# A change to a kernel

A Trainium2 kernel in raw Bass. Each change is traced through the code before it is run; then its result is given, and at the end why.

## The inputs

The reference program's inputs, by name, type and shape:

~~~text
L0_attn_x: float32 [2, 2048, 256]
L0_attn_W_attn: float32 [256, 768]
L0_attn_b_attn: float32 [768]
L0_attn_W_proj: float32 [256, 256]
L0_attn_b_proj: float32 [256]
L0_attn_omega: float32 [16, 128]
L0_ffn_Wg: float32 [4, 256]
L0_ffn_bg: float32 [4]
L0_ffn_Wi: float32 [1024, 256]
L0_ffn_Wo: float32 [256, 1024]
L0_ffn_A: float32 [4, 4, 256]
L0_ffn_B: float32 [4, 1024, 4]
L0_c: float32 [2, 256]
L0_wmod: float32 [256, 1536]
~~~

## The kernel

This version passes the check below. Parts that the changes do not touch are left out, as marked.

~~~python
from contextlib import ExitStack
import concourse.bass as bass
from concourse import mybir
P = 128
B, SEQ, C = 2, 2048, 256
H, DH, M = 16, 16, 128
F, E, R = 1024, 4, 4
T = 512
NT = T // P
KT = C // P
FT = F // P
NB = B * SEQ // T
BLOCKS_PER_ROW = SEQ // T
PAIRS = H // 2
GROUP = 4
GROUPS = H // GROUP
VA = P // GROUP
PAIR_ROWS = 2 * DH
XROWS = 3 * PAIR_ROWS + 4
LORA = E * R
LROWS = 96
LOGIT_ROW = 96
EPS_LN = 1e-5
EPS_DEN = 1e-6 * M
Q_SCALE = DH ** -0.5
TILES = 6
RUN = TILES // 2
RING = 3
PAD = -3.0e38
AHEAD = {0: 1, 1: 1, 2: 2, 3: 1, 5: 1, 6: 1, 7: 1, 8: 1, 9: 2, 10: 1}
assert sum(AHEAD.values()) == 2 * TILES
HALF = PAIRS // 2
def qk_columns(j):
# ... lines 34 to 40 stand in the diff
F32 = mybir.dt.float32
F32R = mybir.dt.float32r
CONSTS = {"ident": P, "causal": P, "headsum": VA, "prio": E, "expert": 2}
class Signal:
    def __init__(self, sem, per):
        self.sem, self.per = sem, per
    def at(self, n, c):
# ... lines 48 to 55 stand in the diff
            return ctx.enter_context(nc.sbuf_tensor(name, shape, dt))
        def sig(name, per=0):
            return Signal(ctx.enter_context(nc.semaphore(name)), per)
        const = sb("const", [P, sum(CONSTS.values())])
# ... lines 60 to 63 left out
        ident, causal, headsum, prio, expert = (cols[name] for name in CONSTS)
        wa_r, wa_l = sb("wa_r", [P, KT, 3 * C], F32R), sb("wa_l", [P, KT, 3 * C], F32R)
        wi_r, wi_l = sb("wi_r", [P, KT, F], F32R), sb("wi_l", [P, KT, F], F32R)
        wo_r, wo_l = sb("wo_r", [P, FT, C], F32R), sb("wo_l", [P, FT, C], F32R)
        wp_ga = sb("wp_ga", [P, B, KT, C])
        low_t = sb("low_t", [P, KT, P])
        lora_w, lora_d = sb("lora_w", [LROWS, F], F32R), sb("lora_d", [LROWS, F], F32R)
        omega_x = sb("omega_x", [XROWS, 2 * M], F32R)
        qk_bias = sb("qk_bias", [P, 4])
# ... lines 73 to 81 left out
        cT, sT = sb("cT", [P, KT, B]), sb("sT", [P, KT, B])
# ... lines 83 to 89 left out
        norm_r, norm_l = sb("norm_r", [P, T], F32R), sb("norm_l", [P, T], F32R)
        xq = sb("xq", [XROWS, 2, HALF, 2, T], F32R)
        v_ones = sb("v_ones", [P, NT, H, VA])
        phq = sb("phq", [P, 2, GROUP, T])
        phkT = sb("phkT", [P, 2, 2, T])
        am_phk = sb("am_phk", [P, 3, GROUP, T])
        am = am_phk[:, 0]
        prod_sb = sb("prod_sb", [P, NT, 2, P])
        s_sb = sb("s_sb", [P, NT, P])
        oT_sb = s_sb
        state = sb("state", [P, 2, GROUPS, P])
        den, rden = sb("den", [P, NT, GROUP]), sb("rden", [P, NT, GROUP])
# ... lines 102 to 108 stand in the diff
        wsum, w1 = sb("wsum", [P, NT]), sb("w1", [P, NT])
        pair_q = [phq[:, i // 2, 2 * (i % 2):2 * (i % 2) + 2] for i in range(4)]
# ... lines 111 to 113 left out
        g, rho = phq[:, 1], am[:, 3]
        yT = phkT[:, 0]
        y = tg[:].rearrange("p b (t c) -> p (b t) c", t=2)
        g_r, g_l = qk_r[:, 0:3], qk_l[:, 0:3]
        r2, lg = am[:, 0:2], am[:, 2]
        low = am_phk[0:LROWS, 2, 0]
        h_f = am_phk[:, 1, 0:2]
        flat = lambda ap: ap.rearrange("p a t -> p (a t)")
        wmod_raw = [[flat(phq[:, 0])[:, 2 * k * C:2 * (k + 1) * C] for k in range(KT)],
# ... lines 123 to 136 stand in the diff
        ring = [bank(f"ring{i}") for i in range(4)]
        pa = [bank("pa0"), bank("pa1")]
        prod = ctx.enter_context(nc.psum_tensor("prod", [P, NT, 2, P], F32))
        pb = [prod[:, 2 * b:2 * b + 2].rearrange("p c k m -> p (c k m)") for b in range(2)]
        turn = ring[RING][:].rearrange("p (c m) -> p c m", c=NT)
# ... lines 142 to 151 stand in the diff
        ld_cond, ld_x, ld_const = sig("ld_cond"), [sig("ld_x0"), sig("ld_x1")], sig("ld_const")
# ... lines 153 to 166 stand in the diff
        hT_ps, hT_r, hT_parts = sig("hT_ps", 2), sig("hT_r", 4), sig("hT_parts", 2)
        qk_ps, sq_ready = sig("qk_ps", 4), sig("sq_ready", 4)
        qk_split = sig("qk_split", 4)
# ... lines 170 to 174 left out
        v_ps, v_done = sig("v_ps", 2), sig("v_done", 2)
        proj_ps, exp_done = sig("proj_ps", PAIRS * TILES), sig("exp_done", PAIRS * TILES)
# ... lines 177 to 193 left out
        z1_ps, r1_done, z2_ps = sig("z1_ps", FT), sig("r1_done", FT), sig("z2_ps", FT)
        r2_done, g_sum, g_high, g_low = (sig(name, FT) for name in ("r2_done", "g_sum", "g_high", "g_low"))
        wo_mm, wo_first, fin = sig("wo_mm", FT), sig("wo_first", 1), sig("fin", 2)
# ... lines 197 to 199 left out
        out_rows = out.rearrange("b (n t p) c -> (b n) p t c", p=P, t=NT)
        def block_rows(rows, n):
# ... lines 202 to 209 stand in the diff
        @block.sync
        def _(sp):
            def load(signal, *pairs):
# ... lines 213 to 240 stand in the diff
            sp.sem_inc(scaled.sem, scaled.per)
            def send(n, j):
                wait(sp, qk_split, n, j + 1)
                for part, src in enumerate((qk_r, qk_l)):
                    sp.dma_start(parts_out[part, j // 2, :, j % 2], src[:, j, :].bitcast(F32)).then_inc(qk_out[j // 2].sem, 16)
            def send_norms(n, half):
                for part, src in enumerate((norm_r, norm_l)):
                    for kind in range(2):
                        row = (2 * half + kind) * VA
                        sp.dma_start(norms_out[half, part, :, :, kind].rearrange("a i t -> (a i) t"),
                                     src[row:row + 2 * GROUP, :].bitcast(F32)).then_inc(norm_out[half].sem, 16)
            def fetch_qk(n, half, pairs, signal):
                wait(sp, qk_out[half], n, qk_out[half].per)
# ... lines 254 to 257 left out
            def fetch_norms(n, half, pairs, signal):
                wait(sp, norm_out[half], n, norm_out[half].per)
# ... lines 260 to 263 left out
            def first_front():
                send(0, 0)
                send(0, 1)
                wait(sp, norm_split, 0, 1)
# ... lines 268 to 272 left out
                wait(sp, norm_split, 0, 2)
# ... lines 274 to 278 left out
            def next_front(n):
# ... lines 280 to 284 left out
                wait(sp, norm_split, n, 2)
# ... lines 286 to 290 left out
            def load_xr(n):
                wait(sp, read_ps, n, GROUPS - 1)
                sp.dma_start(xr[:], block_rows(x_rows, n)).then_inc(xr_loaded.sem, 16)
            def ffn_stores(n):
                dst = block_rows(out_rows, n)
                for b in range(2):
                    wait(sp, fin, n, b + 1)
                    sp.dma_start(dst[:, 2 * b:2 * b + 2, :],
                                 tg[:, b, :].rearrange("p (t c) -> p t c", t=2)).then_inc(out_done.sem, 16)
            first_front()
            sp.wait_ge(wp_done.sem, B)
            sp.sem_inc(tok_free.sem, 1)
            with sp.Fori(0, NB - 1) as i:
                wait(sp, tok_free, i, 1)
                sp.dma_start(tok[:], block_rows(x_rows, i + 1)).then_inc(x_loaded.sem, 16)
# ... lines 306 to 310 left out
            wait(sp, out_done, NB, out_done.per)
        @block.tensor
        def _(pe):
# ... lines 314 to 317 left out
            def setup_mods(step):
                pe.wait_ge(ld_mod[step].sem, 16 * KT)
# ... lines 320 to 329 left out
                mm.then_inc(mods_ps.sem, 1)
            def setup_gate(q):
# ... lines 332 to 336 left out
                mm.then_inc(gates_ps.sem, 1)
            def transpose1(n, after=None):
                for ready in hn_ready:
                    wait(pe, ready, n, ready.per)
                for k in range(KT):
                    if after is not None:
                        wait(pe, exp_done, after, PAIRS * TILES - RING + k + 1)
# ... lines 344 to 367 left out
            def values(n, halves=range(2)):
                for t in (2 * b + c for b in halves for c in range(2)):
                    dst = pb[t // 2][:, t % 2 * C:(t % 2 + 1) * C]
                    tt = slice(t * P, (t + 1) * P)
                    for k in range(KT):
                        mm = split3(dst, h_r[:, k, tt], h_l[:, k, tt],
# ... lines 374 to 408 stand in the diff
                        wait(pe, moved[0], n, moved[0].per)
# ... lines 410 to 418 stand in the diff
                        wait(pe, exp_done, n, tile - RING + 1)
                    if k < 4:
                        mm = pe.matmul(dst[:], omega_x[:, k // 2 * M:(k // 2 + 1) * M], xq[:, p // HALF, p % HALF, k % 2, :],
                                       start=True, stop=True)
                    else:
                        for c in range(2):
                            t = (2 * (k - 4) + c) * P
                            mm = pe.matmul(dst[:, c * 2 * M:(c + 1) * 2 * M], xq[:, p // HALF, p % HALF, 1, t:t + P], omega_x[:],
                                           start=True, stop=True)
                    mm.then_inc(proj_ps.sem, 1)
            def scores(n, q, a):
                if q:
                    wait(pe, exp_done, n, q * TILES + 2 * a + 2)
                if q == 0:
                    wait(pe, exp_done, n, 2 * TILES)
# ... lines 434 to 442 left out
            def products(n, gr):
                if gr == 0:
                    wait(pe, v_done, n, 2)
                wait(pe, am_done, n, GROUP * (gr + 1))
                wait(pe, exp_done, n, 2 * TILES * (gr + 1))
# ... lines 448 to 462 left out
            def state_reads(n, gr):
                wait(pe, s_step, n, (NT + 1) * (gr + 1))
                for c in range(NT):
                    for j in range(GROUP):
                        rows = slice(j * VA, (j + 1) * VA)
                        mm = pe.matmul(turn[rows, c, :], s_sb[:, c, rows], query(2 * gr + j // 2)[:, j % 2, c * P:(c + 1) * P],
                                       start=True, stop=True)
                mm.then_inc(read_ps.sem, 1)
            def out_transpose(n, gr):
                wait(pe, oT_added, n, gr + 1)
                for c in range(NT):
                    mm = pe.transpose(turn[:, c, :], oT_sb[:, c, :], ident)
                mm.then_inc(o_ps.sem, 1)
            def attend(n, front_next):
# ... lines 477 to 483 stand in the diff
                features(n, 2, second)
                scores(n, 1, 1)
                features(n, 3, first)
                products(n, 0)
                features(n, 3, second)
# ... lines 489 to 491 left out
                features(n, 4, first)
                scores(n, 3, 0)
                features(n, 4, second)
# ... lines 495 to 533 left out
            def projection(n, front_next):
                if front_next:
                    wait(pe, qk_split, n + 1, 2)
# ... lines 537 to 556 left out
            def ffn_head(n, front_next):
                if front_next:
                    wait(pe, qk_split, n + 1, 4)
# ... lines 560 to 581 left out
                rows = slice(LOGIT_ROW, LOGIT_ROW + E)
# ... lines 583 to 603 left out
            def experts(n, front_next):
                tile = 0
                if front_next:
                    wait(pe, v_done, n + 1, 2)
# ... lines 608 to 653 left out
            pe.wait_ge(ld_mod[1].sem, 16 * KT)
            setup_gate(0)
            norms(0, 1)
# ... lines 657 to 687 stand in the diff
                    qk(n + 1, 3, [0])
                y_transpose(n, 1)
                projection(n, front_next)
                if front_next:
                    qk(n + 1, 3, [1])
                    values(n + 1)
# ... lines 694 to 698 left out
            attend(NB - 1, False)
            after_attend(NB - 1, False)
# ... lines 701 to 707 stand in the diff
                qk = slice(0, 2 * C)
                for k in range(KT):
                    act.activation(wa_r[:, k, qk], wa_raw[k][:, qk], ACT.Copy, scale=Q_SCALE).then_inc(wa_high.sem, 1)
            def setup_values():
                v = slice(2 * C, 3 * C)
                for k in range(KT):
                    act.activation(wa_r[:, k, v], wa_raw[k][:, v], ACT.Copy).then_inc(wa_high.sem, 1)
            def setup_bias():
                act.wait_ge(ld_qkb.sem, 16)
                act.activation(qk_bias[:], qk_bias[:], ACT.Copy, scale=Q_SCALE).then_inc(set_act.sem, 1)
            def setup_gate(q):
                act.wait_ge(gates_ps.sem, q + 1)
                act.activation((ga_rows, gb_rows)[q], pb[q].rearrange("p (b c) -> p b c", b=B),
                               ACT.Copy).then_inc(gates_sb.sem, 1)
# ... lines 722 to 726 left out
            def front_hT(n):
                wait(act, mod1_set, n, 1)
                for k in range(KT):
                    wait(act, hT_ps, n, k + 1)
                    for dst in (h_f, h_r):
                        act.activation(dst[:, k, :], ring[k][:], ACT.Identity, bias=mod1_now[:, KT + k:KT + k + 1],
                                       scale=mod1_now[:, k:k + 1]).then_inc(hT_r.sem, 1)
            def front_qk(n, j):
                wait(act, qk_ps, n, j + 1)
                col = j % 2 * 2 + j // 2
                act.activation(qk_r[:, j, :], qk_bank[j][:], ACT.Identity, bias=qk_bias[:, col:col + 1])
                act.activation(qk_sq[:, j, :], qk_bank[j][:], ACT.Square,
                               bias=qk_bias[:, col:col + 1]).then_inc(sq_ready.sem, 1)
            def front_norm(n, half):
                wait(act, norm_mm, n, half + 1)
                rows = slice(2 * half * VA, 2 * (half + 1) * VA)
                act.activation(norm_r[rows], norm_bank[half][rows], ACT.Copy).then_inc(norm_full.sem, 1)
# ... lines 744 to 764 stand in the diff
                        c = 2 * (k - 4) * P
                        dst = am_phk[:, 1 + slot, 2 * (q % 2):2 * (q % 2) + 2, c:c + 2 * P]\
                            .rearrange("p a (c m) -> p c a m", c=2)
                        src = bank_of[:].rearrange("p (c a m) -> p c a m", c=2, a=2)
                    else:
                        dst = (query(q)[:, k // 2, :], phkT[:, q % 2, k // 2, :])[k % 2]
                        src = bank_of[:]
                    act.activation(dst, src, ACT.Exp).then_inc(exp_done.sem, 1)
            def attend(n, front_next):
                def copy(gr):
                    wait(act, prod_ps, n, 2 * gr + 1)
                    if gr:
                        wait(act, oT_added, n, gr)
                    act.activation(prod_sb[:, 0:2].rearrange("p c k m -> p (c k m)"), pb[0],
                                   ACT.Copy).then_inc(copied[0].sem, 1)
# ... lines 780 to 783 left out
                act.wait_ge(wp_done.sem, B)
# ... lines 785 to 797 left out
            def y_copy(n):
                for k in range(KT):
                    wait(act, yT_ps, n, k + 1)
                    act.activation(yT[:, k, :], y_bank[k], ACT.Copy).then_inc(yT_done.sem, 1)
            def ffn(n, front_next):
# ... lines 803 to 813 left out
                for k in range(KT):
                    wait(act, h2_full[k], n, 1)
                    act.activation(h_r[:, k, :], h_f[:, k, :], ACT.Copy).then_inc(h2_r.sem, 1)
# ... lines 817 to 819 left out
                act.activation(lg, ring[2][:], ACT.Copy).then_inc(lg_done.sem, 1)
                act.activation(low.bitcast(F32R), ring[2][0:LROWS, :], ACT.Copy).then_inc(low_high.sem, 1)
# ... lines 822 to 824 left out
                for f in range(FT + 3):
# ... lines 826 to 830 left out
                    if f == 0:
                        wait(act, rho_ps, n, 1)
                        act.activation(rho, pa[1][:], ACT.Copy).then_inc(rho_done.sem, 1)
                    if front_next and f > 0:
                        for _ in range(AHEAD.get(f, 0) + (AHEAD[0] if f == 1 else 0)):
                            features(n + 1, tile // TILES, [tile % TILES])
                            tile += 1
                    if 1 <= f <= FT:
# ... lines 839 to 845 left out
                        act.activation(g_r[:, k % 3, :], g[:, k % 4, :], ACT.Copy).then_inc(g_high.sem, 1)
            setup()
# ... lines 848 to 853 stand in the diff
            front_norm(0, 0)
            front_qk(0, 3)
# ... lines 856 to 869 stand in the diff
                    front_qk(n + 1, 1)
                    front_qk(n + 1, 2)
# ... lines 872 to 881 left out
        def _(dve):
# ... lines 883 to 888 left out
                return step
            def setup_constants():
# ... lines 891 to 897 stand in the diff
                dve.wait_ge(set_act.sem, 1)
                step(dve.tensor_scalar(ex[:, 0, 0:KT * B], s_col, 1.0, None, ALU.add))
                step(dve.reciprocal(exo[:, 0, 0:KT * B], ex[:, 0, 0:KT * B]))
                step(dve.tensor_tensor(s_col, c_col, exo[:, 0, 0:KT * B], ALU.mult))
# ... lines 902 to 904 left out
            def setup_mods(step):
                dve.wait_ge(mods_ps.sem, step + 1)
                mods = (pa[0], ring[0])[step][:, 0:8 * B].rearrange("p (m b) -> p b m", b=B)[:, :, 4 * step:4 * step + 4]
                dst = (mod1, mod2)[step][:, :, (0, 2 * C)[step]:]
                mod_step(dve.tensor_scalar(dst[:, :, 0:KT], mods[:, :, 0:KT], 1.0, None, ALU.add))
                mod_step(dve.tensor_copy(dst[:, :, KT:2 * KT], mods[:, :, KT:2 * KT]))
                if step == 0:
# ... lines 912 to 918 stand in the diff
                                  ALU.subtract).then_inc(om_done.sem, 1)
            def setup_wa(cols):
                for k in range(KT):
                    dve.wait_ge(wa_high.sem, (k if cols == 0 else KT + k) + 1)
                    w = slice(0, 2 * C) if cols == 0 else slice(2 * C, 3 * C)
                    if cols == 0:
                        dve.scalar_tensor_tensor(wa_l[:, k, w], wa_raw[k][:, w], Q_SCALE, wa_r[:, k, w].bitcast(F32),
                                                 ALU.mult, ALU.subtract).then_inc(wa_low.sem, 1)
                    else:
                        dve.tensor_tensor(wa_l[:, k, w], wa_raw[k][:, w], wa_r[:, k, w].bitcast(F32),
                                          ALU.subtract).then_inc(wa_low.sem, 1)
# ... lines 930 to 940 left out
            def normalize_apply(n, src, pool, ready):
                wait(dve, pool, n, 1)
                for t in range(NT // 2):
                    dve.tensor_scalar(tok[:, t, :], src[:, t, :], mv[:, t, 0:1], rstd[:, t:t + 1],
                                      ALU.subtract, ALU.mult).then_inc(ready.sem, 1)
# ... lines 946 to 962 left out
            def split_h(n, rounded, per, parts, ks=range(KT)):
                for k in ks:
                    wait(dve, rounded, n, per * (k + 1))
                    dve.tensor_tensor(h_l[:, k, :], h_f[:, k, :], h_r[:, k, :].bitcast(F32),
                                      ALU.subtract).then_inc(parts.sem, 1)
            def split_qk(n, j):
                wait(dve, sq_ready, n, j + 1)
                col = j % 2 * 2 + j // 2
                dve.scalar_tensor_tensor(qk_l[:, j, :], qk_bank[j][:], qk_bias[:, col:col + 1],
                                         qk_r[:, j, :].bitcast(F32), ALU.add, ALU.subtract).then_inc(qk_split.sem, 1)
            def split_norm(n, half):
                wait(dve, norm_full, n, half + 1)
                rows = slice(2 * half * VA, 2 * (half + 1) * VA)
                dve.tensor_tensor(norm_l[rows], norm_bank[half][rows], norm_r[rows].bitcast(F32),
                                  ALU.subtract).then_inc(norm_split.sem, 1)
            def split_norms(n):
                wait(dve, norm_full, n, 2)
                dve.tensor_tensor(norm_l[:], norm_bank[1][:], norm_r[:].bitcast(F32),
                                  ALU.subtract).then_inc(norm_split.sem, 2)
            def values(n, halves=range(2)):
                for b in halves:
                    wait(dve, v_ps, n, b + 1)
                    dve.tensor_tensor(v_ones[:, 2 * b:2 * b + 2, :, 0:DH],
# ... lines 986 to 1008 stand in the diff
                dve.tensor_tensor(am[:, 2 * (q % 2) + a, :].rearrange("p (c t) -> p c t", c=NT),
                                  score_bank(q, a)[:].rearrange("p (c t) -> p c t", c=NT),
                                  over_tiles(causal, NT), ALU.min).then_inc(am_done.sem, 1)
            def advance_state(n, gr):
# ... lines 1013 to 1017 left out
                dve.tensor_copy(s_sb[:, 0, :], start).then_inc(s_step.sem, 1)
                for c in range(NT):
                    wait(dve, s_step, n, c0 + c + 1)
                    after = s_sb[:, c + 1, :] if c + 1 < NT else state[:, 1, gr, :]
                    dve.tensor_tensor(after, s_sb[:, c, :], turn[:, c, :], ALU.add).then_inc(s_step.sem, 1)
            def add_reads(n, gr):
                wait(dve, read_ps, n, gr + 1)
                dve.tensor_tensor(oT_sb[:], prod_sb[:, :, 0, :], turn, ALU.add).then_inc(oT_added.sem, 1)
            def divide(n, gr):
# ... lines 1027 to 1030 left out
                dve.tensor_scalar(den[:], o[:, :, :, DH], EPS_DEN, None, ALU.add).then_inc(y_step.sem, 1)
# ... lines 1032 to 1038 left out
            def attend(n, front_next):
                def copy(gr):
                    wait(dve, prod_ps, n, 2 * gr + 2)
                    if gr:
                        wait(dve, oT_added, n, gr)
                    dve.tensor_copy(prod_sb[:, 2:4].rearrange("p c k m -> p (c k m)"), pb[1])\
                        .then_inc(copied[1].sem, 1)
# ... lines 1046 to 1086 left out
            def residual(n):
                wait(dve, xr_biased, n, 1)
                for b in range(2):
                    wait(dve, prj_ps, n, b + 1)
                    two = xr[:, 2 * b:2 * b + 2, :].rearrange("p t c -> p (t c)")
                    dve.tensor_tensor(two, pa[b][:], two, ALU.add).then_inc(x2_step.sem, 1)
# ... lines 1093 to 1103 left out
            def normalize_third(n):
                wait(dve, ln2_pool, n, 3)
                dve.tensor_scalar(tok[:, 2, :], xr[:, 2, :], mv[:, 2, 0:1], rstd[:, 2:3],
                                  ALU.subtract, ALU.mult).then_inc(h2n_vec.sem, 1)
# ... lines 1108 to 1149 left out
            def ratio(n):
# ... lines 1151 to 1153 left out
                dve.tensor_reduce(wsum[:], exo[:, :, 0:E], AX.X, ALU.add).then_inc(rt.sem, 1)
            def mask_low(n, front_next):
# ... lines 1156 to 1160 left out
                dve.tensor_tensor(low_both, low, pa[1][0:LROWS], ALU.mult).then_inc(low_masked.sem, 1)
            def experts(n):
                wait(dve, rho_done, n, 1)
                for f in range(FT + 1):
# ... lines 1165 to 1168 left out
                    if f >= 1:
                        k = f - 1
                        wait(dve, g_high, n, k + 1)
                        dve.tensor_tensor(g_l[:, k % 3, :], g[:, k % 4, :], g_r[:, k % 3, :].bitcast(F32),
                                          ALU.subtract).then_inc(g_low.sem, 1)
# ... lines 1174 to 1177 left out
            def finish(n):
                for b in range(2):
                    if b == 0:
                        wait(dve, wo_first, n, 1)
                    else:
                        wait(dve, wo_mm, n, FT)
# ... lines 1184 to 1191 left out
            def ffn_rest(n, front_next):
# ... lines 1193 to 1195 left out
                dve.tensor_tensor(low[64:96, :].bitcast(F32R), lg[64:96], low[64:96, :], ALU.subtract).then_inc(low_split.sem, 1)
# ... lines 1197 to 1206 left out
            normalize_apply(0, tok, ln1_pool, hn_ready[0])
            setup_mods(0)
# ... lines 1209 to 1214 stand in the diff
            split_qk(0, 2)
# ... lines 1216 to 1232 stand in the diff
                if front_next:
                    split_qk(n + 1, 2)
# ... lines 1235 to 1239 left out
                if front_next:
                    values(n + 1, [0])
                split_h(n, h2_r, 1, h2_parts)
                if front_next:
                    values(n + 1, [1])
# ... lines 1245 to 1248 left out
                after_attend(i, True)
            attend(NB - 1, False)
# ... lines 1251 to 1267 stand in the diff
                pool.tensor_scalar(lora_w[:], lora_w[:].bitcast(F32), expert[0:LROWS, 0:1], None,
                                   ALU.mult).then_inc(lora_parts.sem, 1)
            def gate(q, rows):
                pool.wait_ge(gates_sb.sem, q + 1)
                pool.tensor_scalar(half_sign, rows, 0.0, 0.5, ALU.is_ge, ALU.subtract).then_inc(set_gate.sem, 1)
                pool.wait_ge(set_gate.sem, 4 * q + 1)
                pool.tensor_tensor(rows, rows, half_sign, ALU.mult).then_inc(set_gate.sem, 1)
                pool.wait_ge(set_gate.sem, 4 * q + 2)
                pool.tensor_scalar(rows, rows, 0.125, 4.0, ALU.max, ALU.mult).then_inc(set_gate.sem, 1)
                pool.wait_ge(set_gate.sem, 4 * q + 3)
                pool.tensor_tensor(rows, rows, half_sign, ALU.mult).then_inc(set_gate.sem, 1)
# ... lines 1279 to 1309 left out
            def residual(n):
                wait(pool, xr_loaded, n, 16)
                wait(pool, mod2_set, n, 1)
# ... lines 1313 to 1322 stand in the diff
            gate_projection()
            lora_by_expert()
# ... lines 1325 to 1333 left out
def constants():
    import numpy as np
    r = np.arange(P)
    ident = np.eye(P, dtype=np.float32)
    causal = np.where(r[:, None] <= r[None, :], np.finfo(np.float32).max, 0).astype(np.float32)
    headsum = np.zeros((P, VA), np.float32)
    for p in range(P):
        h = p // DH
        headsum[p, h % 2 * GROUP + h // 2] = 1
# ... lines 1343 to 1362 stand in the diff
        arrays[f"in_{name}"] = a
        args.append(nc.dram_tensor(f"in_{name}", a.shape, mybir.dt.from_np(a.dtype), kind="ExternalInput").ap())
    out = nc.dram_tensor("out_x", (B, SEQ, C), F32, kind="ExternalOutput").ap()
    parts_out = nc.dram_tensor("qk_parts", (2, 2, P, 2, T), F32, kind="Internal").ap()
    norms_out = nc.dram_tensor("norm_parts", (2, 2, 2, HALF, 2, T), F32, kind="Internal").ap()
    build(nc, *args, out, parts_out, norms_out)
    r = run_bass_kernel_spmd(nc, [arrays], core_ids=[0])
    return r.results[0]["out_x"]
~~~

## The check

Each version is built for the chip and then run in the instruction-level simulator with its race detector on. The run must end, and the outputs must be finite and agree with the reference within bounds. A version can fail by a data race, a semaphore race, a deadlock, NaN or inf, wrong values, a read of memory that it has not written, or a refusal by the build. The simulator fills memory that was never written with NaN and refuses most reads of bytes that still belong to an earlier tile. The race detector takes semaphore waits and drains, with what follows from them, as order. Queue order serves between TensorE's matmuls and transposes, except in the row-tile case below; on another engine it does not order a compute instruction's write after an earlier compute instruction's read, whatever the distance. It also counts as data races, when nothing orders them, two engines on one PSUM bank and 32-partition quadrant, reads included; two matmuls from different row tiles of one tiling mode into one bank and quadrant; and two Pool instructions in which different Q7 cores both read or both write the same 16 partitions, the cores being counted from each operand's start partition. A wait on an engine's compute instruction covers its earlier compute instructions. Most reads of SBUF or PSUM bytes last written under another tensor's name are refused, padding included.

## Change 1, to the kernel above

~~~diff
--- before.py
+++ after.py
@@ -34,7 +34,7 @@
     kind, half = j % 2, j // 2
     return slice(kind * C + half * P, kind * C + (half + 1) * P)
 LORA_TILES = FT // 2
-LORA_DONE = 10
+LATE = 5
 ALU = mybir.AluOpType
 ACT = mybir.ActivationFunctionType
 AX = mybir.AxisListType
@@ -48,8 +48,8 @@
         return n * self.per + c
 def wait(eng, signal, n, c):
     eng.wait_ge(signal.sem, signal.at(n, c))
-def build(nc, x, w_attn, b_attn, w_proj, b_proj, omega, wg, bg, wi, wo, lora_a, lora_b, cond, wmod,
-          consts, norm_rows, out, parts_out, norms_out):
+def build(nc, x, w_attn, b_attn, b_columns, w_proj, b_proj, omega_rows, bg, wi_t, wo_t, low_cols, lora_rows, c_cols, wmod,
+          consts, out, parts_out, norms_out):
     ctx = ExitStack()
     with ctx:
         def sb(name, shape, dt=F32):
@@ -102,7 +102,6 @@
         tg = sb("tg", [P, 2, 2 * C])
         low_both = norm_r[0:LROWS]
         mk = sb("mk", [P, NT, LROWS])
-        lora_stage = [mk[:], s_sb[:, :, 0:LROWS]]
         route = sb("route", [P, 8, NT, E])
         rmax = sb("rmax", [P, 4, NT])
         ex, exo = sb("ex", [P, NT, E + 1]), sb("exo", [P, NT, E + 1])
@@ -123,14 +122,13 @@
                     [flat(phq[:, 1])[:, 4 * k * C:4 * (k + 1) * C] for k in range(KT)]]
         wa_raw = [flat(phkT[:, k])[:, 0:3 * C] for k in range(KT)]
         wi_raw = [flat(am_phk[:, 2, 2 * k:2 * k + 2]) for k in range(2)]
-        wo_raw = [flat(am[:, 2 * k:2 * k + 2]) for k in range(KT)]
-        low_raw = tg[:, 1, 0:C]
+        wo_raw = [flat(am[:, 2 * h:2 * h + 2]) for h in range(2)]
         om_f = am_phk[0:XROWS, 1, 3, 0:2 * M]
         bp_row = tg[:, 1, C:2 * C]
         half_sign = tok[:, 0:B]
         ga_rows, wp = xr[:, 0:B], xr[:, B:B + KT]
         gb_rows = mod2[:, :, 0:C]
-        lora_raw = prod_sb[:, 0, 0, :].rearrange("p (e t r) -> p t e r", t=FT, e=E)
+        lora_raw = prod_sb[0:LROWS].rearrange("p c k m -> p (c k m)")
         s_rep = tg[:].rearrange("p b n -> p (b n)")[:, 0:KT * B * P].rearrange("p (k b m) -> p k b m", k=KT, b=B)
         def bank(name):
             return ctx.enter_context(nc.psum_tensor(name, [P, 512], F32))
@@ -142,10 +140,7 @@
         qk_bank = [pa[0], pa[1], ring[2], ring[1]]
         y_bank = [ring[0][:], pb[0]]
         norm_bank = [ring[RING], ring[0]]
-        lead_bank = [ring[RING], pa[0], pa[1]]
-        wi_bank = [pa[0], pa[1], ring[2], ring[1]]
-        wo_bank = [ring[1], ring[2], ring[0], ring[2]]
-        low_bank, lora_bank = ring[1], [ring[0], ring[1]]
+        lead_bank = [ring[RING], pa[0], pa[1], ring[1], ring[2]]
         z_bank = [ring[3], ring[1], ring[0], ring[2]]
         score_bank = lambda q, a: (pa if q else pb)[a]
         proj_bank = lambda tile: pb[tile % 2] if tile < 2 * TILES else ring[tile % RING]
@@ -153,14 +148,14 @@
         ld_mod = [sig("ld_mod0"), sig("ld_mod1")]
         ld_wa, ld_qkb, ld_vb, ld_om, ld_wi, ld_wo = (sig("ld_" + x) for x in ("wa", "qkb", "vb", "om", "wi", "wo"))
         ld_lora, ld_wp, ld_low = sig("ld_lora"), sig("ld_wp"), sig("ld_low")
-        om_zero, om_high, om_done = sig("om_zero"), sig("om_high"), sig("om_done")
+        om_high, om_done = sig("om_high"), sig("om_done")
         set_const, set_silu, set_mod = (sig("set_" + x) for x in ("const", "silu", "mod"))
         wa_high, wa_low = sig("wa_high"), sig("wa_low")
         gates_sb, set_gate = sig("gates_sb"), sig("set_gate")
-        set_act, mods_ps, gates_ps, set_pool = sig("set_act"), sig("mods_ps"), sig("gates_ps"), sig("set_pool")
+        set_act, mods_ps, gates_ps = sig("set_act"), sig("mods_ps"), sig("gates_ps")
         wp_done = sig("wp_done")
         bias_gated = sig("bias_gated")
-        late_pe, late_vec, late_act = sig("late_pe"), sig("late_vec"), sig("late_act")
+        late_vec, late_act = sig("late_vec"), sig("late_act")
         wo_high = sig("wo_high")
         x_loaded, tok_free = sig("x_loaded", 16), sig("tok_free", 1)
         ln1_vec, ln1_pool, hn_ready = sig("ln1_vec", 10), sig("ln1_pool", 2), [sig("hn_vec", 2), sig("hn_act", 2)]
@@ -202,8 +197,6 @@
             return rows[n] if isinstance(n, int) else rows[bass.ds(n, 1)].rearrange("o p t c -> p (o t) c")
         def over_tiles(row, k):
             return row.rearrange("p (o w) -> p o w", o=1).broadcast_to([P, k, row.shape[1]])
-        def lora_cols(tile, half):
-            return tile.rearrange("r (p h t) -> r h t p", h=2, t=LORA_TILES)[:, half]
         def last_bc(ap, k):
             return ap.broadcast_to([ap.shape[0], ap.shape[1], k])
         block = ctx.enter_context(nc.Block())
@@ -213,28 +206,20 @@
                 for dst, src in pairs:
                     sp.dma_start(dst, src, allow_slow_non_contiguous=True).then_inc(signal.sem, 16)
             row_bc = lambda ap, w: ap.rearrange("(o c) -> o c", o=1).broadcast_to([P, w])
-            load(ld_cond, *((cT[:, k, :], cond[:, k * P:(k + 1) * P].rearrange("b p -> p b")) for k in range(KT)))
+            load(ld_cond, (cT[:].rearrange("p k b -> p (k b)"), c_cols))
             w_rows = lambda w, k, cols: w[k * P:(k + 1) * P, cols]
             for b in range(2):
                 load(ld_x[b], (tok[:, 2 * b:2 * b + 2, :], x_rows[0, :, 2 * b:2 * b + 2, :]))
-            load(ld_mod[0], *((wmod_raw[0][k], w_rows(wmod, k, slice(0, 2 * C))) for k in range(KT)))
             load(ld_const, (const[:], consts))
-            load(ld_wa, *((wa_raw[k], w_rows(w_attn, k, slice(0, 3 * C))) for k in range(KT)))
-            load(ld_qkb, (qk_bias[:], b_attn[0:2 * C].rearrange("(j p) -> p j", p=P)))
+            load(ld_qkb, (qk_bias[:], b_columns))
             load(ld_mod[1], *((wmod_raw[1][k], w_rows(wmod, k, slice(2 * C, 6 * C))) for k in range(KT)))
-            sp.wait_ge(om_zero.sem, 1)
-            load(ld_om, *((om_f[k * PAIR_ROWS + a * DH:k * PAIR_ROWS + (a + 1) * DH, a * M:(a + 1) * M], omega)
-                          for a in range(2) for k in range(3)))
-            load(ld_om, (om_f[3 * PAIR_ROWS:XROWS, :], norm_rows))
-            load(ld_wi, *((wi_raw[k].rearrange("p (t d) -> p t d", t=FT // 2),
-                           wi.rearrange("(k t p) d -> k p t d", k=2, p=P)[k]) for k in range(2)))
+            load(ld_om, (om_f, omega_rows))
+            load(ld_wi, *((wi_raw[k], wi_t[k * P:(k + 1) * P, :]) for k in range(KT)))
             load(ld_vb, (v_bias[:], row_bc(b_attn[2 * C:3 * C], C)))
-            load(ld_wo, *((wo_raw[k], w_rows(wo, k, slice(0, F))) for k in range(KT)))
-            load(ld_lora, (lora_raw.rearrange("p t e r -> p e t r"), lora_b.rearrange("e (p t) r -> p e t r", p=P)))
-            sp.wait_ge(set_pool.sem, 1)
-            a_rows = lora_a.rearrange("e r d -> (e r) d")
-            load(ld_low, *((low_raw[q * LORA:(q + 1) * LORA, :], a_rows) for q in range(6)),
-                 (low_raw[LOGIT_ROW:LOGIT_ROW + E, :], wg))
+            load(ld_wo, *((wo_raw[h].rearrange("p (t c) -> p t c", c=C),
+                           wo_t[h * 4 * P:(h + 1) * 4 * P, :].rearrange("(t p) c -> p t c", p=P)) for h in range(2)))
+            load(ld_lora, (lora_raw, lora_rows))
+            load(ld_low, (low_t[:].rearrange("p k m -> p (k m)"), low_cols))
             load(ld_wp, (bp_row, row_bc(b_proj, C)), (wp, w_proj.rearrange("(k p) n -> p k n", p=P)),
                  (bg_row[:], row_bc(bg, E)))
             sp.sem_inc(out_done.sem, out_done.per)
@@ -374,35 +359,10 @@
                                     wa_r[:, k, 2 * C:3 * C], wa_l[:, k, 2 * C:3 * C], k == 0, k == KT - 1)
                     if t % 2:
                         mm.then_inc(v_ps.sem, 1)
-            def setup_wi(q):
-                wait(pe, qk_split, 0, q + 1)
-                k, half = q // 2, q % 2
-                for t in range(4):
-                    mm = pe.transpose(wi_bank[q][:, t * P:(t + 1) * P],
-                                      wi_raw[half][:, t * C + k * P:t * C + (k + 1) * P], ident)
-                mm.then_inc(late_pe.sem, 1)
-            def setup_low():
-                pe.wait_ge(ld_low.sem, 16 * 7)
-                for k in range(KT):
-                    mm = pe.transpose(low_bank[:, k * P:(k + 1) * P], low_raw[:, k * P:(k + 1) * P], ident)
-                mm.then_inc(late_pe.sem, 1)
-            def setup_lora(half):
-                if half == 0:
-                    pe.wait_ge(set_pool.sem, 13)
-                for t in range(LORA_TILES):
-                    mm = pe.transpose(lora_bank[half][0:LROWS, t * P:(t + 1) * P], lora_stage[half][:, t, :], ident)
-                mm.then_inc(late_pe.sem, 1)
-            def setup_wo(q):
-                for t in range(2):
-                    for k in range(KT):
-                        f = (2 * q + t) * P
-                        mm = pe.transpose(wo_bank[q][:, (t * KT + k) * P:(t * KT + k + 1) * P],
-                                          wo_raw[k][:, f:f + P], ident)
-                mm.then_inc(late_pe.sem, 1)
             def features(n, p, tiles=range(TILES), lead=False):
                 for k in tiles:
                     tile = p * TILES + k
-                    dst = lead_bank[tile % 3] if lead else proj_bank(tile)
+                    dst = lead_bank[tile % 5] if lead else proj_bank(tile)
                     if tile == 0 and lead:
                         pe.wait_ge(lead_moved.sem, 4 * 16)
                     if tile == 0 and not lead:
@@ -410,9 +370,9 @@
                     if tile == PAIRS // 2 * TILES:
                         wait(pe, moved[1], n, moved[1].per)
                     if tile == 0 and lead:
-                        pe.wait_ge(late_vec.sem, 2)
-                    if lead and tile >= 3:
-                        wait(pe, exp_done, n, tile - 2)
+                        wait(pe, qk_split, n, 4)
+                    if lead and tile >= 5:
+                        wait(pe, exp_done, n, tile - 4)
                     if not lead and 2 <= tile < 2 * TILES:
                         wait(pe, exp_done, n, tile - 1)
                     if tile >= 2 * TILES + RING:
@@ -477,7 +437,7 @@
                 first, second = range(RUN), range(RUN, TILES)
                 scores(n, 0, 0)
                 scores(n, 0, 1)
-                pe.wait_ge(late_vec.sem, 10)
+                pe.wait_ge(late_vec.sem, LATE)
                 pe.wait_ge(moved[0].sem, moved[0].per)
                 features(n, 2, first)
                 scores(n, 1, 0)
@@ -657,31 +617,15 @@
             setup_gate(1)
             wait(pe, norm_split, 0, 2)
             setup_mods(1)
-            pe.wait_ge(ld_wi.sem, 16 * 2)
-            for q in range(4):
-                setup_wi(q)
             pe.wait_ge(gates_sb.sem, 1)
             values(0, [0])
-            features(0, 0, range(RUN), lead=True)
-            pe.wait_ge(ld_wo.sem, 16 * KT)
-            pe.wait_ge(late_vec.sem, 4)
-            setup_wo(0)
-            features(0, 0, range(RUN, TILES), lead=True)
             pe.wait_ge(gates_sb.sem, 2)
             values(0, [1])
-            setup_wo(1)
-            features(0, 1, range(RUN), lead=True)
+            features(0, 0, lead=True)
+            features(0, 1, lead=True)
             pe.wait_ge(set_mod.sem, 4)
-            setup_wo(2)
-            pe.wait_ge(late_vec.sem, 5)
-            setup_low()
-            features(0, 1, range(RUN, TILES), lead=True)
-            pe.wait_ge(late_vec.sem, 6)
-            setup_wo(3)
-            pe.wait_ge(late_vec.sem, 7)
-            setup_lora(0)
-            pe.wait_ge(late_act.sem, 5)
-            setup_lora(1)
+            pe.wait_ge(ld_low.sem, 16)
+            wait(pe, v_done, 0, 2)
             def after_attend(n, front_next):
                 y_transpose(n, 0)
                 if front_next:
@@ -701,7 +645,11 @@
         @block.scalar
         def _(act):
             def setup():
-                act.wait_ge(ld_cond.sem, 16 * KT)
+                for k in range(KT):
+                    act.dma_start(wmod_raw[0][k], wmod[k * P:(k + 1) * P, 0:2 * C]).then_inc(ld_mod[0].sem, 16)
+                for k in range(KT):
+                    act.dma_start(wa_raw[k], w_attn[k * P:(k + 1) * P, :]).then_inc(ld_wa.sem, 16)
+                act.wait_ge(ld_cond.sem, 16)
                 act.activation(sT[:], cT[:], ACT.Exp, scale=-1.0).then_inc(set_act.sem, 1)
                 normalize_rest(0)
                 act.wait_ge(ld_wa.sem, 16 * KT)
@@ -744,21 +692,17 @@
             def front_norms(n):
                 wait(act, norm_mm, n, 2)
                 act.activation(norm_r[:], norm_bank[1][:], ACT.Copy).then_inc(norm_full.sem, 2)
-            def setup_wi(q):
-                act.wait_ge(late_pe.sem, q + 1)
-                act.activation(wi_r[:, q // 2, q % 2 * T:(q % 2 + 1) * T], wi_bank[q][:], ACT.Copy).then_inc(late_act.sem, 1)
-            def setup_low():
-                act.wait_ge(late_pe.sem, 8)
-                act.activation(low_t[:].rearrange("p k m -> p (k m)"), low_bank[:, 0:KT * P],
-                               ACT.Copy).then_inc(late_act.sem, 1)
-            def setup_lora(half):
-                act.wait_ge(late_pe.sem, 10 + half)
-                act.activation(lora_cols(lora_w[:], half), lora_bank[half][0:LROWS, :].rearrange("r (t p) -> r t p", p=P),
-                               ACT.Copy).then_inc(late_act.sem, 1)
+            def setup_wi():
+                act.wait_ge(ld_wi.sem, 16 * KT)
+                for k in range(KT):
+                    act.activation(wi_r[:, k, :], wi_raw[k], ACT.Copy).then_inc(late_act.sem, 1)
+            def setup_lora():
+                act.wait_ge(ld_lora.sem, 16)
+                act.activation(lora_w[:], lora_raw, ACT.Copy).then_inc(late_act.sem, 1)
             def features(n, q, tiles, lead=False):
                 for k in tiles:
                     tile = q * TILES + k
-                    bank_of = lead_bank[tile % 3] if lead else proj_bank(tile)
+                    bank_of = lead_bank[tile % 5] if lead else proj_bank(tile)
                     wait(act, proj_ps, n, tile + 1)
                     slot = q // 2 % 2
                     if k >= 4:
@@ -848,6 +792,7 @@
             front_hT(0)
             setup_bias()
             setup_values()
+            setup_wi()
             act.wait_ge(set_act.sem, 2)
             for j in range(3):
                 front_qk(0, j)
@@ -856,14 +801,9 @@
             setup_gate(0)
             front_norm(0, 1)
             setup_gate(1)
-            for q in range(4):
-                setup_wi(q)
+            setup_lora()
             features(0, 0, range(TILES), lead=True)
-            features(0, 1, range(RUN), lead=True)
-            setup_low()
-            features(0, 1, range(RUN, TILES), lead=True)
-            setup_lora(0)
-            setup_lora(1)
+            features(0, 1, range(TILES), lead=True)
             def after_attend(n, front_next):
                 if front_next:
                     front_qk(n + 1, 0)
@@ -891,7 +831,6 @@
                 for tile, value in ((neg_half[:], -0.5), (state[:], 0.0),
                                     (v_ones[:, :, :, DH:VA], 1.0)):
                     dve.memset(tile, value).then_inc(set_const.sem, 1)
-                dve.memset(om_f, 0.0).then_inc(om_zero.sem, 1)
             def setup_silu():
                 step = chain(set_silu)
                 c_col, s_col = (ap[:].rearrange("p k b -> p (k b)") for ap in (cT, sT))
@@ -912,7 +851,7 @@
                     dve.tensor_copy(mod1_now[:], mod1[:, 0, :]).then_inc(mod1_set.sem, 1)
             def setup_omega():
                 low = slice(PAIR_ROWS, 2 * PAIR_ROWS)
-                dve.wait_ge(ld_om.sem, 16 * 7)
+                dve.wait_ge(ld_om.sem, 16)
                 dve.tensor_copy(omega_x[:], om_f).then_inc(om_high.sem, 1)
                 dve.wait_ge(om_high.sem, 1)
                 dve.tensor_tensor(omega_x[low, :], om_f[low, :], omega_x[low, :].bitcast(F32),
@@ -986,23 +925,22 @@
                                       pb[b].rearrange("p (t h d) -> p t h d", t=2, d=DH),
                                       over_tiles(v_bias[:], 2).rearrange("p t (h d) -> p t h d", d=DH),
                                       ALU.add).then_inc(v_done.sem, 1)
-            def setup_wi(q):
-                dve.wait_ge(late_act.sem, q + 1)
-                w = slice(q % 2 * T, (q % 2 + 1) * T)
-                dve.tensor_tensor(wi_l[:, q // 2, w], wi_bank[q][:], wi_r[:, q // 2, w].bitcast(F32),
-                                  ALU.subtract).then_inc(late_vec.sem, 1)
-            def setup_lora(half):
-                dve.wait_ge(late_act.sem, 6 + half)
-                dve.tensor_tensor(lora_cols(lora_w[32:64], half),
-                                  lora_bank[half][32:64, :].rearrange("r (t p) -> r t p", p=P),
-                                  lora_cols(lora_w[32:64].bitcast(F32), half), ALU.subtract).then_inc(late_vec.sem, 1)
-            def setup_wo(q):
-                dve.wait_ge(late_pe.sem, (5, 6, 7, 9)[q])
-                two = slice(2 * q, 2 * q + 2)
-                high = wo_r[:, two, :].rearrange("p t c -> p (t c)")
-                dve.tensor_copy(high, wo_bank[q][:]).then_inc(wo_high.sem, 1)
-                dve.wait_ge(wo_high.sem, q + 1)
-                dve.tensor_tensor(wo_l[:, two, :].rearrange("p t c -> p (t c)"), wo_bank[q][:],
+            def setup_wi():
+                for k in range(KT):
+                    dve.wait_ge(late_act.sem, k + 1)
+                    dve.tensor_tensor(wi_l[:, k, :], wi_raw[k], wi_r[:, k, :].bitcast(F32), ALU.subtract)\
+                       .then_inc(late_vec.sem, 1)
+            def setup_lora():
+                dve.wait_ge(late_act.sem, KT + 1)
+                dve.tensor_tensor(lora_w[32:64], lora_raw[32:64], lora_w[32:64].bitcast(F32), ALU.subtract)\
+                   .then_inc(late_vec.sem, 1)
+            def setup_wo(h):
+                dve.wait_ge(ld_wo.sem, 16 * 2)
+                four = slice(4 * h, 4 * h + 4)
+                high = wo_r[:, four, :].rearrange("p t c -> p (t c)")
+                dve.tensor_copy(high, wo_raw[h]).then_inc(wo_high.sem, 1)
+                dve.wait_ge(wo_high.sem, h + 1)
+                dve.tensor_tensor(wo_l[:, four, :].rearrange("p t c -> p (t c)"), wo_raw[h],
                                   high.bitcast(F32), ALU.subtract).then_inc(late_vec.sem, 1)
             def causal_scores(n, q, a):
                 wait(dve, a_ps, n, 2 * q + a + 1)
@@ -1209,6 +1147,7 @@
             setup_wa(0)
             split_h(0, hT_r, 2, hT_parts)
             setup_wa(1)
+            setup_wi()
             split_qk(0, 0)
             split_qk(0, 1)
             setup_omega()
@@ -1216,17 +1155,12 @@
             split_norm(0, 0)
             split_qk(0, 3)
             split_norm(0, 1)
+            setup_wo(0)
             setup_mods(1)
-            for q in range(4):
-                setup_wi(q)
             dve.wait_ge(ld_vb.sem, 16)
-            values(0, [0])
-            setup_wo(0)
-            values(0, [1])
-            for q in range(1, 4):
-                setup_wo(q)
-            setup_lora(0)
-            setup_lora(1)
+            values(0)
+            setup_wo(1)
+            setup_lora()
             dve.wait_ge(ld_wp.sem, 16 * 3)
             dve.wait_ge(bias_gated.sem, 1)
             def after_attend(n, front_next):
@@ -1251,17 +1185,8 @@
             after_attend(NB - 1, False)
         @block.gpsimd
         def _(pool):
-            def setup():
-                pool.memset(low_raw, 0.0).then_inc(set_pool.sem, 1)
-            def setup_lora():
-                pool.wait_ge(ld_lora.sem, 16)
-                for half, stage in enumerate(lora_stage):
-                    for q in range(6):
-                        pool.tensor_copy(stage[:, :, q * LORA:(q + 1) * LORA].rearrange("p t (e r) -> p t e r", r=R),
-                                         lora_raw[:, LORA_TILES * half:LORA_TILES * (half + 1)])\
-                            .then_inc(set_pool.sem, 1)
             def lora_by_expert():
-                pool.wait_ge(late_vec.sem, LORA_DONE)
+                pool.wait_ge(late_vec.sem, LATE)
                 pool.tensor_scalar(lora_d[:], lora_w[:].bitcast(F32), expert[0:LROWS, 1:2], None,
                                    ALU.mult).then_inc(lora_parts.sem, 1)
                 pool.wait_ge(lora_parts.sem, 1)
@@ -1313,10 +1238,8 @@
                 wait(pool, y_step, n, 3 * GROUPS)
                 two = xr[:]
                 pool.tensor_tensor(two, two, over_tiles(bpg_now, NT), ALU.add).then_inc(xr_biased.sem, 1)
-            setup()
             pool.wait_ge(set_const.sem, 1)
             rstd_of(0, ln1_vec, ln1_pool)
-            setup_lora()
             gate(0, ga_rows)
             gate_bias()
             gate(1, gb_rows)
@@ -1343,20 +1266,40 @@
     prio = np.broadcast_to(np.arange(E, 0, -1, dtype=np.float32), (P, E))
     expert = np.stack([r % 32 < LORA, r % 32 >= LORA], 1).astype(np.float32)
     consts = np.concatenate([ident, causal, headsum, prio, expert], 1)
-    rows = np.zeros((4, 2 * M), np.float32)
+    rows = np.zeros((XROWS, 2 * M), np.float32)
     for part in range(2):
         for a in range(2):
-            rows[2 * part + a, a * M:(a + 1) * M] = -0.5
-    return {"consts": np.ascontiguousarray(consts), "norm_rows": rows}
-_INS = ['L0_attn_x', 'L0_attn_W_attn', 'L0_attn_b_attn', 'L0_attn_W_proj', 'L0_attn_b_proj', 'L0_attn_omega',
-        'L0_ffn_Wg', 'L0_ffn_bg', 'L0_ffn_Wi', 'L0_ffn_Wo', 'L0_ffn_A', 'L0_ffn_B', 'L0_c', 'L0_wmod',
-        'consts', 'norm_rows']
+            rows[3 * PAIR_ROWS + 2 * part + a, a * M:(a + 1) * M] = -0.5
+    return {"consts": np.ascontiguousarray(consts), "norm_rows_padded": rows}
+def laid_out(inputs):
+    import numpy as np
+    rows = {name: np.asarray(inputs[name]) for name in inputs}
+    low = np.zeros((P, C), np.float32)
+    low[0:6 * LORA] = np.tile(rows['L0_ffn_A'].reshape(LORA, C), (6, 1))
+    low[LOGIT_ROW:LOGIT_ROW + E] = rows['L0_ffn_Wg']
+    omega = rows['norm_rows_padded'].copy()
+    for k in range(3):
+        for a in range(2):
+            omega[k * PAIR_ROWS + a * DH:k * PAIR_ROWS + (a + 1) * DH, a * M:(a + 1) * M] = rows['L0_attn_omega']
+    return {
+        'wi_columns': rows['L0_ffn_Wi'].T,
+        'wo_columns': rows['L0_ffn_Wo'].T,
+        'low_columns': low.T.reshape(KT, P, P).transpose(1, 0, 2).reshape(P, KT * P),
+        'lora_rows': np.tile(rows['L0_ffn_B'].transpose(0, 2, 1).reshape(LORA, F), (6, 1)),
+        'omega_rows': omega,
+        'c_columns': rows['L0_c'].T.reshape(KT, P, B).transpose(1, 0, 2).reshape(P, KT * B),
+        'qk_bias_columns': rows['L0_attn_b_attn'][0:2 * C].reshape(4, P).T,
+    }
+_INS = ['L0_attn_x', 'L0_attn_W_attn', 'L0_attn_b_attn', 'qk_bias_columns', 'L0_attn_W_proj', 'L0_attn_b_proj',
+        'omega_rows', 'L0_ffn_bg', 'wi_columns', 'wo_columns', 'low_columns', 'lora_rows', 'c_columns', 'L0_wmod',
+        'consts']
 def kernel(**inputs):
     import numpy as np
     import concourse.bacc as bacc
     from concourse.bass_utils import run_bass_kernel_spmd
     nc = bacc.Bacc("TRN2", target_bir_lowering=False, num_devices=1)
     inputs = {**inputs, **constants()}
+    inputs = {**inputs, **laid_out(inputs)}
     arrays, args = {}, []
     for name in _INS:
         a = np.ascontiguousarray(inputs[name])
~~~

### Trace

1. Hunks in order.
- Constants: `LORA_DONE = 10` becomes `LATE = 5`.
- `build` takes host-arranged arrays: `b_columns`, `omega_rows`, `wi_t`, `wo_t`, `low_cols`, `lora_rows`, `c_cols`.
- Buffers: `lora_stage` and `low_raw` go; `wo_raw` is two halves of `am`; `lora_raw` is `prod_sb[0:LROWS]`.
- Banks: `lead_bank` grows to five: ring3, pa0, pa1, ring1, ring2. The transpose banks go.
- Semaphores `om_zero`, `set_pool`, `late_pe` go.
- SP loads: single direct loads, no waits; `wmod` part 0 and `w_attn` move to the scalar queue.
- PE: setup transposes go; lead features use `% 5` and a `qk_split` wait; the `ld_low` and `v_done` waits are added.
- ACT and DVE: `setup_wi`, `setup_lora`, `setup_wo` read SBUF raw tiles.
- Pool: zeroing and staging removed.
- Host: `laid_out`, `_INS`.

2. Host shapes. Parameters from `x` to `consts` number 15, and `_INS` lists 15 names in the same order.
`wi_columns` is Wi.T, [256, 1024]; `wi_t[k * P:(k + 1) * P, :]` is [128, 1024], and `flat(am_phk[:, 2, 2 * k:2 * k + 2])` is 2*512 = 1024 wide.
The old transposes put column half*512 + t*128 + p at f, which is the same order.
`wo_columns` is [1024, 256]; half h takes rows 512h to 512h+511 as (t p), giving [p, t, c], which matches `wo_r[:, four, :]`.
Old `setup_wo` put f tile 2q+t and column k*128+c in the same places.

3. LoRA and low. The old load took f = p*8+t and `lora_cols` restored (p h t), hence standard f order, rows (e r) repeated six times.
`B.transpose(0, 2, 1).reshape(LORA, F)` tiled six times gives [96, 1024] with row e*4+r. `prod_sb[0:96]` flattened is 4*2*128 = 1024.
For `low_columns`, element [p, k, m] is low[m, k*128+p], as the old transpose gave; the unused rows are zero.
`omega` rows k*32+a*16 at columns a*M agree with the old six loads; the four -0.5 rows now start at 96, total 100 = XROWS.
`c_columns` gives [p, k, b], and `qk_bias_columns` gives [p, j]. Values agree.

4. Are the raw tiles fresh when loaded without waits? `om_f` lies in `am_phk[:,1,3]`, `wi_raw` in `am_phk[:,2]`, `wo_raw` in `am_phk[:,0]`, `lora_raw` in `prod_sb`; no printed setup instruction writes these ranges before its load.
`om_f` has all 100 rows by 256 columns loaded, so the lost memset leaves no NaN. `low_t` is wholly loaded, 256 columns.
ACT's own queue fills `phq[:,0]` and `phkT`; the Trainium skill's DMA page states that a DMA's full increment means its data has landed. `ld_wa` is awaited at 16*KT = 32 and receives two times 16. `ld_mod[0]` is likewise 32.
`act.wait_ge(ld_cond.sem, 16)` matches one load; DVE's later `c_col` read follows `set_act` 1, which follows that wait.

5. `late_act`: `setup_wi` gives 1 and 2, `setup_lora` gives 3. DVE waits k+1 = 1, 2 and then KT+1 = 3.
`late_vec`: wi 1, 2; `setup_wo(0)` 3; `setup_wo(1)` 4; lora 5. `LATE = 5` is reached once and last. ACT's order wi then lora and DVE's order wi, wo, lora agree with the counts.
Pool's `lora_by_expert` waits 5, so `lora_w` is complete.

6. Lead banks. Can tile 3 overwrite ring1 while block 0's `qk_bank[3]` is still read?
Tile 0 waits `wait(pe, qk_split, n, 4)`; DVE's fourth `split_qk` follows `sq_ready` 4, issued by ACT after both its reads. This covers pa0, pa1, ring2 and ring1.
Ring3 was `norm_bank[0]`; `split_norm(0, 0)` precedes `split_qk(0, 3)` on DVE and itself waits for ACT. Closed for all five.
Reuse: tile 5 takes ring3 again and waits `exp_done` 1; tile 8 takes ring1 and waits 4, the exp of tile 3; tile 11 takes pa0 and waits 7, the exp of tile 6. ACT indexes `tile % 5` too.

7. SBUF written by lead exps. q=0 writes `am_phk[:,1,0:2]`, which is `h_f`; q=1 writes `am_phk[:,1,2:4]`, which covers `om_f`.
`split_h(0)` and `setup_omega` both precede `split_qk(0, 3)` on DVE, so `qk_split` 4 carried through `proj_ps` orders these. That wait also makes `omega_x` ready.
`phkT` holds `wa_raw`: `setup_wa(1)` on DVE also precedes, and it followed ACT's reads through `wa_high`.
`phq[:,0]` held `wmod_raw[0]`, read by PE's mods matmuls, earlier in PE order than `proj_ps`.
Neither lead pair touches slot 1, so `wi_raw` survives until `features(n, 2, second)`, which follows the `late_vec` 5 wait.

8. Does `causal_scores(0, 0, a)` overwrite `wo_raw[0]` while `setup_wo(0)` still reads it? Scores for pair 0 are issued before the `LATE` wait, and DVE queue order does not order a write after a read.
But DVE itself runs `setup_wo(1)` between: `dve.wait_ge(wo_high.sem, h + 1)` with h=1 waits on a DVE instruction later than `setup_wo(0)`'s subtract, and such a wait covers earlier ones. Closed by that line.
`wo_raw[1]` is `am[:,2:4]`, written by pair 1's causal scores; `scores(n, 1, 0)` is after `pe.wait_ge(late_vec.sem, LATE)`, and DVE waits `a_ps`. Closed.

9. `prod_sb`: ACT's `copy(0)` and DVE's `copy(0)` wait `prod_ps`, produced by PE after `late_vec` 5, which follows the last `lora_raw` read on both engines.

10. PSUM after the lead. `scores(0, 0, ...)` writes pb0 and pb1. Their readers were ACT gates, awaited by `gates_sb` 1 and 2 before `values`, and DVE values, awaited by the new `wait(pe, v_done, 0, 2)`.
Scores at q=0 also wait `exp_done` 12, so every lead bank is drained. Tiles 12, 13, 14 go to ring0, ring1, ring2; ring0's last readers, `split_norm(0,1)` and `setup_mods(1)`, precede the later `late_vec` increments on DVE. Pair 1 scores in pa0 and pa1 are after exp 12. No bank conflict shows.

11. Cycles. SP's printed loads hold no wait now. ACT: `setup_wi` needs only `ld_wi`; `setup_lora` only `ld_lora`.
DVE's `setup_wi` before `split_qk(0, 0)` waits for ACT work issued before `front_qk`. PE's lead waits need `lead_moved`, `qk_split` 4 and ACT exps; none needs DVE `values`, whose `v_ps` comes earlier in PE order.
PE's `set_mod` 4 needs DVE `setup_mods(1)`, preceded directly by `setup_wo(0)` on `ld_wo` 32. No cycle.

12. Operand rules. `lora_w[32:64]`, `lora_raw[32:64]` and the output all start at partition 32; the DVE pairs of `setup_wi` and `setup_wo` start at 0. Raw reads are F32, results F32R as before.
Pool loses its staging; `rstd_of` and `gate(0, ...)` become neighbours, `gate` waits `gates_sb`, and its printed full-row operands start at partition 0.
SBUF does not grow: every changed raw tile is an alias.
Lines left out could still name a removed signal; nothing printed does.

13. Weighing: no fault found. The riskiest new access is the causal score write over `wo_raw[0]`, closed by `dve.wait_ge(wo_high.sem, h + 1)` in `setup_wo(1)`; next is the five-bank lead, closed by `wait(pe, qk_split, n, 4)`. The forecast is a pass.

Verdict before the run: it passes the check (chance of passing: 88 in 100).

### Result

The version passed the check. It also gave the right result on a Trainium2 chip.

## Why change 1 passed

A near version failed with a data race:

~~~text
PsumBankConflict: PSUM bank conflict (core 0): PE WRITE(prod) and the earlier DVE READ(prod) both use PSUM bank 6, partitions 0-31, and nothing orders them: the earlier instruction is DVE instruction #43 and engine PE is only synchronized with DVE instructions through #42.
Prior Instruction I-2551 : DVE TensorTensor wait:S[v_ps]>=1 out=[dt.float32@v_ones_set:[[2048, 128], [32, 32], [1, 16]]] in=[dt.float32@prod_set:[[1024, 128], [1, 512]], dt.float32@v_bias_set:[[256, 128], [0, 2], [1, 256]]] op=AluOpType.add  update:S[v_done]++1
[cut]
~~~

From that version to this one:

~~~diff
--- before.py
+++ after.py
@@ -198,6 +198,4 @@
         def over_tiles(row, k):
             return row.rearrange("p (o w) -> p o w", o=1).broadcast_to([P, k, row.shape[1]])
-        def lora_cols(tile, half):
-            return tile.rearrange("r (p h t) -> r h t p", h=2, t=LORA_TILES)[:, half]
         def last_bc(ap, k):
             return ap.broadcast_to([ap.shape[0], ap.shape[1], k])
@@ -628,4 +626,5 @@
             pe.wait_ge(set_mod.sem, 4)
             pe.wait_ge(ld_low.sem, 16)
+            wait(pe, v_done, 0, 2)
             def after_attend(n, front_next):
                 y_transpose(n, 0)
~~~

The place that broke in the near version was the hand-over of the two `pb` banks, which are halves of `prod`. In setup DVE's `values(0)` reads `pb[b]` into `v_ones`; afterwards PE's `scores(n, 0, 0)` and `scores(n, 0, 1)` write the same banks, since `score_bank` gives `pb` for q = 0. The lead feature tiles do not touch `pb`, so their `exp_done` waits order only ACT's reads, not DVE's. The line that holds is `wait(pe, v_done, 0, 2)`: each half's `tensor_tensor` increments `v_done` on completion, so a count of 2 means that both reads are done.

The near version lacked that line. Its message names a PE write to `prod` and the earlier DVE read, a TensorTensor that waits `v_ps` >= 1, adds `v_bias` and updates `v_done`: the first half of `values`, hence `pb[0]`. PE was synchronized with DVE only through the instruction before it. The PE writer is not printed; likely it is `scores(0, 0, 0)`. The rule, that two engines on one PSUM bank and quadrant need an order, is in the check and in the Trainium skill's PSUM page.

Before the change PE's waits on late `late_vec` counts, such as 7 for `setup_lora(0)`, followed `values` on DVE and covered those reads; removing the transposes removed them.

The trace in hindsight. The forecast was right. Step 10 decided it: it quotes `wait(pe, v_done, 0, 2)` and ties it to DVE's reads of the `pb` banks before the scores. The ranking in step 13 put the write over `wo_raw[0]` first and left this line out, although the near run shows that the kernel fails without it. Step 10 is also right that `split_norm(0,1)` and `setup_mods(1)`, the last readers of ring0, precede the later `late_vec` increments on DVE: counts 4 and 5 follow both. Step 10 relied on the `scores` body, partly left out, and step 12 on unseen lines not naming removed signals; the pass settles these for the build and simulator.

To carry over. When setup matmuls or transposes are removed from PE, list the waits that went with them and check whether one also ordered another engine's last read of a PSUM bank that PE writes next; if so, and no wait that is left covers that read, PE needs a wait that does.
